# A change to a kernel

A Trainium2 kernel in Tile for eight cores. Each change is traced through the code before it is run; then its result is given, and at the end why.

## The inputs

From the reference program:

~~~python
kernel_name = 'mk_sandwich_d1_jaxref_r8_614a85'
_drawn_inputs = setup_float32
def setup_float32(seed: int=0):
    np.random.seed(seed)
    _w = jnp.asarray
    def _L0_attn_setup():
        import jax, jax.numpy as jnp
        import numpy as np
        DIM = 128
        key = jax.random.key(0)
        kx, kw = jax.random.split(key)
        x = jax.random.normal(kx, (4, 256, DIM), dtype=jnp.float32)
        W_qkv = jax.random.normal(kw, (3 * DIM, DIM), dtype=jnp.float32) * DIM ** (-0.5)
        return {'x': x, 'W_qkv': W_qkv}
    _L0_attn_in = _L0_attn_setup()
    def _L0_ffn_setup():
        import jax, jax.numpy as jnp
        import numpy as np
        D_IN, D_HID = (128, 512)
        def _ternary(key, shape):
            return jax.random.randint(key, shape, -1, 2).astype(jnp.float32)
        def _tlin(x, w, s):
            return jnp.einsum('bsi,oi->bso', x, w) * s
        key = jax.random.key(0)
        ks = jax.random.split(key, 12)
        inv = lambda fan: 1.0 / np.sqrt(fan).astype(np.float32)
        return {'x': jax.random.normal(ks[0], (4, 256, D_IN), dtype=jnp.float32), 'w1_w': _ternary(ks[1], (D_HID, D_IN)), 'w1_s': jax.random.uniform(ks[2], (D_HID,), dtype=jnp.float32) * inv(D_IN), 'w2_w': _ternary(ks[3], (D_HID, D_IN)), 'w2_s': jax.random.uniform(ks[4], (D_HID,), dtype=jnp.float32) * inv(D_IN), 'h1_w': _ternary(ks[5], (D_HID, D_HID)), 'h1_s': jax.random.uniform(ks[6], (D_HID,), dtype=jnp.float32) * inv(D_HID), 'h2_w': _ternary(ks[7], (D_HID, D_HID)), 'h2_s': jax.random.uniform(ks[8], (D_HID,), dtype=jnp.float32) * inv(D_HID), 'w3_w': _ternary(ks[9], (D_IN, D_HID)), 'w3_s': jax.random.uniform(ks[10], (D_IN,), dtype=jnp.float32) * inv(D_HID)}
    _L0_ffn_in = _L0_ffn_setup()
    _d = {'L0_attn_x': _L0_attn_in['x'], 'L0_attn_W_qkv': _L0_attn_in['W_qkv'], 'L0_ffn_w1_w': _L0_ffn_in['w1_w'], 'L0_ffn_w1_s': _L0_ffn_in['w1_s'], 'L0_ffn_w2_w': _L0_ffn_in['w2_w'], 'L0_ffn_w2_s': _L0_ffn_in['w2_s'], 'L0_ffn_h1_w': _L0_ffn_in['h1_w'], 'L0_ffn_h1_s': _L0_ffn_in['h1_s'], 'L0_ffn_h2_w': _L0_ffn_in['h2_w'], 'L0_ffn_h2_s': _L0_ffn_in['h2_s'], 'L0_ffn_w3_w': _L0_ffn_in['w3_w'], 'L0_ffn_w3_s': _L0_ffn_in['w3_s']}
    _x0 = _d['L0_attn_x']
    _d['L0_attn_x'] = jax.random.normal(jax.random.fold_in(jax.random.key(0), 1), (8, 256, 128), dtype=_x0.dtype)
    del _x0
    return _d
def setup_float32(seed=0):
    import zlib
    import numpy as np
    out = dict(_drawn_inputs(seed))
    spreads = {}
    factors = {}
    for name, (base, spread) in spreads.items():
        noise = np.random.default_rng([zlib.crc32(name.encode()), seed]).standard_normal(out[name].shape)
        drawn = base * np.exp(spread * noise) if base else spread * noise
        out[name] = jnp.asarray(drawn.astype(out[name].dtype))
    for name, factor in factors.items():
        out[name] = (out[name] * factor).astype(out[name].dtype)
    return out
def setup_inputs():
    return {k: jnp.asarray(v).astype(jnp.bfloat16) for k, v in setup_float32(0).items()}
~~~

## The kernel

This version passes the check below.

~~~python
import math
from concourse import bass, mybir
from concourse.kernels.custom_comms.operand import get_peer_info
from concourse.libnrt import PhysicalAddress
F32 = mybir.dt.float32
BF16 = mybir.dt.bfloat16
I32 = mybir.dt.int32
ALU = mybir.AluOpType
ACT = mybir.ActivationFunctionType
AX = mybir.AxisListType
ENG = mybir.EngineType
EPS = 1e-5
GROUPS = [list(range(8))]
def input_shard_spec():
    return {"L0_attn_x": (("core_a", "core_b", "hbm"), None, None)}
def kernel(tc, ins, outs):
    nc = tc.nc
    with (
        tc.sbuf_pool(name="const", bufs=1) as cp,
        tc.sbuf_pool(name="wk", bufs=2) as wk,
        tc.psum_pool(name="ps", bufs=1) as ps,
    ):
        every = cp.tile([128, 8, 256], BF16, name="every")
        with tc.manual_schedule():
            fin, ffn = attention(tc, nc, ins, cp, wk, ps)
            with tc.collective(replica_groups=GROUPS, shared_outs=[every[:]], sems=2) as cc:
                ffn()
                gather(tc, nc, cc, every, fin, outs[0])
def eps_columns():
    left = 128 * EPS
    cols = []
    for i in range(3):
        step = 2.0 ** (math.floor(math.log2(left ** 0.5)) - 7)
        e = step * math.floor(left ** 0.5 / step)
        cols.append(e)
        left -= e * e
    return cols
def root_of(arm):
    for pnc in range(8):
        pa = PhysicalAddress(arm.pa.node_id, arm.pa.rid, pnc)
        if pa.to_logical() == arm.logical - arm.logical % 8:
            return pa
    raise ValueError(arm)
def gather(tc, nc, cc, every, fin, out):
    for arm in tc.SwitchCoreId([ENG.Pool, ENG.SP], n=128):
        rank = arm.logical % 8
        root = root_of(arm)
        to = get_peer_info(arm.pa, root)
        if rank:
            for t in range(2):
                cc.remote_dma(every[:, rank, 128 * t:128 * t + 128], fin[:, t], remote_sem=cc.sems[rank // 4],
                              pid=to.peer_pid, routing_id=to.peer_routing_id, dma_engine_mask=to.peer_dma_mask)
            continue
        cc.wait_entry_barrier(synchronizes=[])
        nc.sync.dma_start(out=out[0].rearrange("(p t) d -> p t d", t=2), in_=fin[:])
        arrivals = [0, 0]
        for pnc in range(8):
            pa = PhysicalAddress(arm.pa.node_id, arm.pa.rid, pnc)
            if pa.to_logical() % 8:
                arrivals[pa.to_logical() % 8 // 4] += 2 * get_peer_info(pa, root).peer_dma_mask.bit_count()
        for g, rows in enumerate((slice(1, 4), slice(4, 8))):
            cc.wait_inc(cc.sems[g], arrivals[g], acquire=[every[:, rows]])
            nc.sync.dma_start(out=out[rows].rearrange("r (p t) d -> p r (t d)", t=2), in_=every[:, rows])
def attention(tc, nc, ins, cp, wk, ps):
    V = nc.vector
    A = nc.scalar
    T = nc.tensor
    G = nc.gpsimd
    S = nc.sync
    wqkv = ins["L0_attn_W_qkv"]
    def bank(i, shape, name, dtype=F32):
        return ps.tile(shape, dtype, name=name, tag=f"bank{i}")
    xt = cp.tile([128, 2, 128], BF16, name="xt")
    S.dma_start(out=xt[:], in_=ins["L0_attn_x"][0].rearrange("(p t) d -> p t d", t=2))
    wq = cp.tile([128, 3, 128], BF16, name="wq")
    A.dma_start(out=wq[:], in_=wqkv[:, :].rearrange("(j e) d -> e j d", j=3))
    w3 = cp.tile([128, 512], BF16, name="w3")
    A.preload_act_table_set("natural_log_exp_and_others")
    A.dma_start(out=w3[:], in_=ins["L0_ffn_w3_w"][:, :])
    wT = {n: cp.tile([128, 1 if n[0] == "w" else 4, 512], BF16, name=n + "T") for n in ("h1", "w1", "w2", "h2")}
    for n in wT:
        S.dma_start_transpose(out=wT[n][:], in_=ins[f"L0_ffn_{n}_w"][:, :])
    ones = cp.tile([128, 512], BF16, name="ones")
    V.memset(ones[:, 0:128], 1.0)
    V.memset(ones[:, 128:512], 1.0)
    epst = cp.tile([128, 1], F32, name="epst")
    V.memset(epst[:], EPS)
    vaug = cp.tile([128, 2, 132], BF16, name="vaug")
    for i, e in enumerate(eps_columns()):
        V.memset(vaug[:, :, 128 + i:129 + i], e)
    V.memset(vaug[:, :, 131:132], 1.0)
    ident = cp.tile([128, 128], BF16, name="ident")
    G.affine_select(out=ident[:], in_=ones[:, 0:128], compare_op=ALU.is_equal, fill=0.0, base=0,
                    pattern=[[-1, 128]], channel_multiplier=1)
    cen = cp.tile([128, 128], BF16, name="cen")
    V.tensor_scalar(cen[:], ident[:], -1.0 / 128, None, ALU.add)
    s3 = cp.tile([128, 1], BF16, name="s3")
    sb = {n: cp.tile([128, 512], BF16, name=n + "s") for n in wT}
    for n in wT:
        G.dma_start(out=sb[n][:], in_=ins[f"L0_ffn_{n}_s"][:].rearrange("(o c) -> o c", o=1).broadcast_to([128, 512]))
    G.dma_start(out=s3[:], in_=ins["L0_ffn_w3_s"][:].rearrange("(p c) -> p c", c=1))
    ws = {n: cp.tile(list(wT[n].shape), BF16, name=n + "w") for n in wT}
    def scale(eng, n, k):
        eng.tensor_tensor(ws[n][:, k], wT[n][:, k], sb[n][:], ALU.mult)
    wb = bank(7, [128, 512], "wb")
    def heat(n, cols=512):
        for _ in range(n):
            T.matmul(wb[:, 0:cols], ones[:, 0:128], ones[:, 0:cols], start=True, stop=True)
    mv1 = cp.tile([128, 2, 2], F32, name="mv1")
    l1 = wk.tile([128, 2], F32, name="l1")
    r1 = wk.tile([128, 2], F32, name="r1")
    st1 = [wk.tile([128, 6], F32, name="st1") for _ in range(2)]
    V.bn_stats(out=st1[0][:], in_=xt[:, 0])
    V.bn_stats(out=st1[1][:], in_=xt[:, 1])
    for t in range(2):
        V.bn_aggr(out=mv1[:, t], in_=st1[t][:])
    for t in range(2):
        A.activation(l1[:, t:t + 1], mv1[:, t, 1:2], ACT.Ln, bias=epst[:])
    for t in range(2):
        A.activation(r1[:, t:t + 1], l1[:, t:t + 1], ACT.Exp, scale=-0.5)
    negm = wk.tile([128, 2], F32, name="negm")
    V.tensor_scalar(negm[:], mv1[:, :, 0], -1.0, None, ALU.mult)
    v1e = wk.tile([128, 2], F32, name="v1e")
    V.tensor_scalar(v1e[:], mv1[:, :, 1], 1.0 + EPS, None, ALU.add)
    heat(5)
    m_ps = bank(0, [128, 128], "m_ps")
    T.matmul(m_ps[:], wq[:, 0], wq[:, 1], start=True, stop=True)
    wv_ps = bank(6, [128, 128], "wv_ps")
    T.matmul(wv_ps[:], wq[:, 2], cen[:], start=True, stop=True)
    msb = cp.tile([128, 128], BF16, name="msb")
    A.mul(msb[:], m_ps[:], 128.0 ** -0.5)
    heat(1, 512)
    heat(2, 128)
    xh = wk.tile([128, 2, 128], BF16, name="xh")
    xhT = cp.tile([128, 2, 128], BF16, name="xhT")
    tT = cp.tile([128, 2, 128], BF16, name="tT")
    for t in range(2):
        V.tensor_scalar(xh[:, t], xt[:, t], mv1[:, t, 0:1], r1[:, t:t + 1], ALU.subtract, ALU.mult)
    for t in range(2):
        xhT_ps = bank(2 + t, [128, 128], f"xhT_ps{t}", BF16)
        T.transpose(xhT_ps[:], xh[:, t], ident[:])
        (V.tensor_copy if t else A.copy)(xhT[:, t], xhT_ps[:])
    for t in range(2):
        t_ps = bank(4 + t, [128, 128], f"t_ps{t}")
        T.matmul(t_ps[:], msb[:], xhT[:, t], start=True, stop=True)
        (V.tensor_copy if t else A.copy)(tT[:, t], t_ps[:])
    heat(1, 320)
    wvT = cp.tile([128, 128], BF16, name="wvT")
    A.copy(wvT[:], wv_ps[:])
    xc = cp.tile([128, 2, 128], F32, name="xc")
    for t in range(2):
        A.activation(xc[:, t], xt[:, t], ACT.Identity, bias=negm[:, t:t + 1])
    s_ps = []
    st_ps = []
    for h in range(2):
        s_ps.append(bank(h, [128, 2, 128], f"s_ps{h}"))
        T.matmul(s_ps[h][:], tT[:, h], xhT[:], start=True, stop=True)
    v_ps = bank(6, [128, 2, 128], "v_ps")
    for t in range(2):
        T.matmul(v_ps[:, t], xhT[:, t], wvT[:], start=True, stop=True)
    for h in range(2):
        st_ps.append(bank(2 + h, [128, 2, 128], f"st_ps{h}"))
        for m in range(2):
            T.matmul(st_ps[h][:, m], xhT[:, m], tT[:, h], start=(m == 0), stop=False)
    A.copy(vaug[:, :, 0:128], v_ps[:])
    d3 = cp.tile([128, 128], BF16, name="d3")
    w3T = cp.tile([128, 4, 128], BF16, name="w3T")
    scale(G, "h1", 1)
    scale(G, "h1", 2)
    scale(G, "w1", 0)
    scale(G, "h1", 3)
    G.tensor_scalar(d3[:], cen[:], s3[:], 1.0, ALU.mult, ALU.mult)
    mx = [wk.tile([128, 1], F32, name="mx") for _ in range(2)]
    dg = [wk.tile([128, 128], BF16, name="dg") for _ in range(2)]
    for h in range(2):
        V.reduce_max(out=mx[h][:], in_=s_ps[h][:].rearrange("p a b -> p (a b)"), axis=AX.X)
    for h in range(2):
        V.tensor_scalar(dg[h][:], ident[:], mx[h][:], -1.0, ALU.mult, ALU.mult)
    scale(V, "h1", 0)
    scale(V, "w2", 0)
    pT = []
    for h in range(2):
        for m in range(2):
            T.matmul(st_ps[h][:, m], ones[:, 0:128], dg[h][:], start=False, stop=(m == 1))
        pT.append(wk.tile([128, 2, 128], BF16, name="pT"))
        A.activation(pT[h][:], st_ps[h][:], ACT.Exp)
    u = []
    ua = []
    for h in range(2):
        ua.append(bank((6, 2)[h], [128, 131], f"ua{h}"))
        u.append(bank(h, [128, 132], f"u{h}"))
        for m in range(2):
            T.matmul(ua[h][:], pT[h][:, m], vaug[:, m, 0:131], start=(m == 0), stop=(m == 1))
        for m in range(2):
            T.matmul(u[h][:], pT[h][:, m], vaug[:, m], start=(m == 0), stop=(m == 1))
    mu = wk.tile([128, 2], F32, name="mu")
    l2 = wk.tile([128, 2], F32, name="l2")
    r2 = wk.tile([128, 2], F32, name="r2")
    i2 = wk.tile([128, 2], F32, name="i2")
    q2 = wk.tile([128, 2], F32, name="q2")
    cr = wk.tile([128, 2], F32, name="cr")
    b3 = wk.tile([128, 2], F32, name="b3")
    l3 = wk.tile([128, 2], F32, name="l3")
    r3 = wk.tile([128, 2], F32, name="r3")
    hs = [slice(h, h + 1) for h in range(2)]
    for h in range(2):
        sq = wk.tile([128, 131], BF16, name="sq")
        A.activation(sq[:], ua[h][:], ACT.Square, scale=128.0 ** -0.5, accum_out=mu[:, hs[h]])
    for h in range(2):
        A.activation(l2[:, hs[h]], mu[:, hs[h]], ACT.Ln)
    for h in range(2):
        A.activation(r2[:, hs[h]], l2[:, hs[h]], ACT.Exp, scale=-0.5)
    for h in range(2):
        V.tensor_scalar(q2[:, hs[h]], u[h][:, 131:132], u[h][:, 131:132], -EPS, ALU.mult, ALU.mult)
        if h:
            V.reciprocal(out=i2[:], in_=mu[:])
        uc = wk.tile([128, 128], F32, name="uc")
        V.scalar_tensor_tensor(uc[:], u[h][:, 0:128], 2.0 / 128, xc[:, h], ALU.mult, ALU.mult, accum_out=cr[:, hs[h]])
    for h in range(2):
        V.scalar_tensor_tensor(b3[:, hs[h]], q2[:, hs[h]], i2[:, hs[h]], v1e[:, hs[h]], ALU.mult, ALU.add)
    for h in range(2):
        A.activation(l3[:, hs[h]], cr[:, hs[h]], ACT.Ln, scale=r2[:, hs[h]], bias=b3[:, hs[h]])
    for h in range(2):
        A.activation(r3[:, hs[h]], l3[:, hs[h]], ACT.Exp, scale=-0.5)
    A.preload_act_table_set("silu_and_others")
    x2c = cp.tile([128, 2, 128], BF16, name="x2c")
    for h in range(2):
        V.scalar_tensor_tensor(x2c[:, h], u[h][:, 0:128], r2[:, hs[h]], xc[:, h], ALU.mult, ALU.add)
    nT = cp.tile([128, 2, 128], BF16, name="nT")
    n = []
    heat(16, 128)
    n_ps = [bank(3, [128, 128], "n_ps0", BF16), bank(7, [128, 128], "n_ps1", BF16)]
    for t in range(2):
        xn = wk.tile([128, 128], BF16, name="xn")
        V.tensor_scalar(xn[:], x2c[:, t], r3[:, t:t + 1], None, ALU.mult)
        T.transpose(n_ps[t][:], xn[:], ident[:])
    for t in range(2):
        V.tensor_copy(nT[:, t], n_ps[t][:])
    fin = cp.tile([128, 2, 128], BF16, name="fin")
    def ffn():
        for k in range(2):
            scale(G, "h2", k)
        a1 = []
        a2 = []
        for h in range(2):
            a1.append(bank((5, 6)[h], [128, 4, 128], f"a1_{h}"))
            a2.append(bank((2, 3)[h], [128, 4, 128], f"a2_{h}"))
            for c in range(4):
                T.matmul(a1[h][:, c], ws["w1"][:, 0, 128 * c:128 * c + 128], nT[:, h], start=True, stop=True)
            for c in range(4):
                T.matmul(a2[h][:, c], ws["w2"][:, 0, 128 * c:128 * c + 128], nT[:, h], start=True, stop=True)
        x2 = cp.tile([128, 2, 128], F32, name="x2")
        for h in range(2):
            V.scalar_tensor_tensor(x2[:, h], u[h][:, 0:128], r2[:, hs[h]], xt[:, h], ALU.mult, ALU.add)
        act = []
        for h in range(2):
            hh = wk.tile([128, 4, 128], BF16, name="hh")
            sg = wk.tile([128, 4, 128], BF16, name="sg")
            for cs in ((slice(0, 1), slice(1, 2), slice(2, 4)) if h == 0 else (slice(0, 2), slice(2, 4))):
                A.activation(sg[:, cs], a1[h][:, cs], ACT.Silu)
                V.tensor_tensor(hh[:, cs], a2[h][:, cs], sg[:, cs], ALU.mult)
            act.append(hh)
        for k in range(2, 4):
            scale(V, "h2", k)
        A.preload_act_table_set("gelu_and_others")
        def hidden(w, rhs, name, banks, k_outer, middle=None):
            where = {}
            for i, lo, hi in banks:
                t = bank(i, [128, hi - lo, 128], f"{name}{lo}")
                for c in range(lo, hi):
                    where[c] = (t, c - lo, c == lo, c == hi - 1)
            order = [(k, c) for k in range(4) for c in range(4)] if k_outer else [(k, c) for c in range(4) for k in range(4)]
            for i, (k, c) in enumerate(order):
                if i == 12 and middle:
                    middle()
                t, j, first, last = where[c]
                T.matmul(t[:, j], w[:, k, 128 * c:128 * c + 128], rhs[:, k], start=(k == 0 and (first or not k_outer)),
                         stop=(k == 3 and (last or not k_outer)))
            return [(where[lo][0][:], lo, hi) for _, lo, hi in banks]
        def gelu(pieces, name):
            g = wk.tile([128, 4, 128], BF16, name=name)
            for piece, lo, hi in pieces:
                A.activation(g[:, lo:hi], piece, ACT.Gelu)
            return g
        def outp(g, y):
            for k in range(4):
                T.matmul(y[:], g[:, k], w3T[:, k], start=(k == 0), stop=(k == 3))
        g1 = []
        g2 = []
        p = hidden(ws["h1"], act[0], "b1_0", ((0, 0, 2), (1, 2, 4)), True)
        g1.append(gelu(p, "g1_0"))
        p = hidden(ws["h1"], act[1], "b1_1", ((4, 0, 2), (7, 2, 4)), True)
        g1.append(gelu(p, "g1_1"))
        p3 = bank(5, [128, 4, 128], "p3")
        for k in range(4):
            T.matmul(p3[:, k], w3[:, 128 * k:128 * k + 128], d3[:], start=True, stop=True)
        V.tensor_copy(w3T[:], p3[:])
        p = hidden(ws["h2"], g1[0], "b2_0", ((2, 0, 2), (6, 2, 4)), True)
        g2.append(gelu(p, "g2_0"))
        y = [bank(4, [128, 128], "y0"), bank(7, [128, 128], "y1")]
        p = hidden(ws["h2"], g1[1], "b2_1", ((3, 0, 1), (0, 1, 2), (1, 2, 3), (5, 3, 4)), False,
                   lambda: outp(g2[0], y[0]))
        g2.append(gelu(p, "g2_1"))
        A.preload_act_table_set("natural_log_exp_and_others")
        outp(g2[1], y[1])
        ys = []
        mv4 = wk.tile([128, 2, 2], F32, name="mv4")
        for h in range(2):
            st4 = wk.tile([128, 6], F32, name="st4")
            ysb = wk.tile([128, 128], F32, name="ysb")
            V.bn_stats(out=st4[:], in_=y[h][:])
            V.tensor_copy(ysb[:], y[h][:])
            V.bn_aggr(out=mv4[:, h], in_=st4[:])
            ys.append(ysb)
        l4 = wk.tile([128, 2], F32, name="l4")
        r4 = wk.tile([128, 2], F32, name="r4")
        A.activation(l4[:], mv4[:, :, 1], ACT.Ln, bias=epst[:])
        A.activation(r4[:], l4[:], ACT.Exp, scale=-0.5)
        for h in range(2):
            V.scalar_tensor_tensor(fin[:, h], ys[h][:], r4[:, h:h + 1], x2[:, h], ALU.mult, ALU.add)
    return fin, ffn
~~~

## The check

Each version is built for the chip and then run in the instruction-level simulator with its race detector on. The run must end, and the outputs must be finite and agree with the reference within bounds. A version can fail by a data race, a semaphore race, a deadlock, NaN or inf, wrong values, a read of memory that it has not written, or a refusal by the build. The simulator fills memory that was never written with NaN and refuses most reads of bytes that still belong to an earlier tile. Tile gives a tile its slot at its first write; tiles of one tag take their slots in the order in which the code first writes them, while other ready work may be reordered; a deadlock over slots is found when the kernel is built.

## Change 1, to the kernel above

~~~diff
--- before.py
+++ after.py
@@ -103,9 +103,9 @@
     def scale(eng, n, k):
         eng.tensor_tensor(ws[n][:, k], wT[n][:, k], sb[n][:], ALU.mult)
     wb = bank(7, [128, 512], "wb")
-    def heat(n, cols=512):
+    def heat(n, cols=512, rhs=ones):
         for _ in range(n):
-            T.matmul(wb[:, 0:cols], ones[:, 0:128], ones[:, 0:cols], start=True, stop=True)
+            T.matmul(wb[:, 0:cols], ones[:, 0:128], rhs[:, 0:cols], start=True, stop=True)
     mv1 = cp.tile([128, 2, 2], F32, name="mv1")
     l1 = wk.tile([128, 2], F32, name="l1")
     r1 = wk.tile([128, 2], F32, name="r1")
@@ -177,7 +177,6 @@
     for h in range(2):
         V.tensor_scalar(dg[h][:], ident[:], mx[h][:], -1.0, ALU.mult, ALU.mult)
     scale(V, "h1", 0)
-    scale(V, "w2", 0)
     pT = []
     for h in range(2):
         for m in range(2):
@@ -214,8 +213,10 @@
         V.tensor_scalar(q2[:, hs[h]], u[h][:, 131:132], u[h][:, 131:132], -EPS, ALU.mult, ALU.mult)
         if h:
             V.reciprocal(out=i2[:], in_=mu[:])
-        uc = wk.tile([128, 128], F32, name="uc")
+        uc = wk.tile([128, 128], BF16, name="uc")
         V.scalar_tensor_tensor(uc[:], u[h][:, 0:128], 2.0 / 128, xc[:, h], ALU.mult, ALU.mult, accum_out=cr[:, hs[h]])
+        if not h:
+            heat(15, 128, uc)
     for h in range(2):
         V.scalar_tensor_tensor(b3[:, hs[h]], q2[:, hs[h]], i2[:, hs[h]], v1e[:, hs[h]], ALU.mult, ALU.add)
     for h in range(2):
@@ -226,14 +227,18 @@
     x2c = cp.tile([128, 2, 128], BF16, name="x2c")
     for h in range(2):
         V.scalar_tensor_tensor(x2c[:, h], u[h][:, 0:128], r2[:, hs[h]], xc[:, h], ALU.mult, ALU.add)
+    x2 = cp.tile([128, 2, 128], F32, name="x2")
+    def residual(h):
+        V.scalar_tensor_tensor(x2[:, h], u[h][:, 0:128], r2[:, hs[h]], xt[:, h], ALU.mult, ALU.add)
+    residual(0)
     nT = cp.tile([128, 2, 128], BF16, name="nT")
     n = []
-    heat(16, 128)
-    n_ps = [bank(3, [128, 128], "n_ps0", BF16), bank(7, [128, 128], "n_ps1", BF16)]
+    n_ps = [bank(3, [128, 128], "n_ps0", BF16), bank(4, [128, 128], "n_ps1", BF16)]
     for t in range(2):
         xn = wk.tile([128, 128], BF16, name="xn")
         V.tensor_scalar(xn[:], x2c[:, t], r3[:, t:t + 1], None, ALU.mult)
         T.transpose(n_ps[t][:], xn[:], ident[:])
+    heat(2, 128)
     for t in range(2):
         V.tensor_copy(nT[:, t], n_ps[t][:])
     fin = cp.tile([128, 2, 128], BF16, name="fin")
@@ -249,9 +254,8 @@
                 T.matmul(a1[h][:, c], ws["w1"][:, 0, 128 * c:128 * c + 128], nT[:, h], start=True, stop=True)
             for c in range(4):
                 T.matmul(a2[h][:, c], ws["w2"][:, 0, 128 * c:128 * c + 128], nT[:, h], start=True, stop=True)
-        x2 = cp.tile([128, 2, 128], F32, name="x2")
-        for h in range(2):
-            V.scalar_tensor_tensor(x2[:, h], u[h][:, 0:128], r2[:, hs[h]], xt[:, h], ALU.mult, ALU.add)
+        scale(V, "w2", 0)
+        residual(1)
         act = []
         for h in range(2):
             hh = wk.tile([128, 4, 128], BF16, name="hh")
@@ -287,9 +291,9 @@
                 T.matmul(y[:], g[:, k], w3T[:, k], start=(k == 0), stop=(k == 3))
         g1 = []
         g2 = []
-        p = hidden(ws["h1"], act[0], "b1_0", ((0, 0, 2), (1, 2, 4)), True)
+        p = hidden(ws["h1"], act[0], "b1_0", ((4, 0, 2), (7, 2, 4)), True)
         g1.append(gelu(p, "g1_0"))
-        p = hidden(ws["h1"], act[1], "b1_1", ((4, 0, 2), (7, 2, 4)), True)
+        p = hidden(ws["h1"], act[1], "b1_1", ((0, 0, 2), (1, 2, 4)), True)
         g1.append(gelu(p, "g1_1"))
         p3 = bank(5, [128, 4, 128], "p3")
         for k in range(4):
@@ -297,8 +301,8 @@
         V.tensor_copy(w3T[:], p3[:])
         p = hidden(ws["h2"], g1[0], "b2_0", ((2, 0, 2), (6, 2, 4)), True)
         g2.append(gelu(p, "g2_0"))
-        y = [bank(4, [128, 128], "y0"), bank(7, [128, 128], "y1")]
-        p = hidden(ws["h2"], g1[1], "b2_1", ((3, 0, 1), (0, 1, 2), (1, 2, 3), (5, 3, 4)), False,
+        y = [bank(0, [128, 128], "y0"), bank(1, [128, 128], "y1")]
+        p = hidden(ws["h2"], g1[1], "b2_1", ((3, 0, 1), (4, 1, 2), (7, 2, 3), (5, 3, 4)), False,
                    lambda: outp(g2[0], y[0]))
         g2.append(gelu(p, "g2_1"))
         A.preload_act_table_set("natural_log_exp_and_others")
~~~

### Trace

1. The diff, hunk by hunk.
 - `heat` gains `rhs=ones`; its matmuls still write `wb` (tag bank7).
 - `scale(V, "w2", 0)` is removed after `scale(V, "h1", 0)`. It wrote `ws["w2"][:, 0]`.
 - `uc` becomes BF16, and `heat(15, 128, uc)` runs after the h=0 product.
 - `x2` is created before `ffn`; `residual(0)` runs there.
 - `heat(16, 128)` is removed, `n_ps1` moves from bank 7 to bank 4, and `heat(2, 128)` follows the transposes.
 - Inside `ffn`, `scale(V, "w2", 0)` and `residual(1)` stand where the `x2` loop was.
 - `b1_0` takes banks 4, 7 and `b1_1` takes banks 0, 1.
 - `y` takes banks 0, 1, and `b2_1` takes banks 3, 4, 7, 5.

2. `def heat(n, cols=512, rhs=ones)`: the default binds at the definition, and `ones` has been created above it, with both memsets covering columns 0:128 and 128:512. Earlier calls such as `heat(5)` therefore read what they read before. This closes.

3. `heat(15, 128, uc)`: is the operand legal and written? The h=0 `uc` is [128, 128] BF16 in SBUF, and `rhs[:, 0:128]` covers it exactly. Both operands are BF16 and the output is 128 fp32 columns, 512 bytes within one bank. The writer is the `V.scalar_tensor_tensor(uc[:], ...)` in the line above, so Tile orders the matmuls after it. The tag `uc` in `wk` has two slots and two tiles are made, so h=1 does not displace h=0. The statistic goes to `cr`, still F32; only the elementwise output narrows, and nothing but the warming matmuls reads it. `wb` is never read, and each warming matmul starts with `start=True`. This closes.

4. `wb` and bank 7: the old successor on that tag was `n_ps1`, and now it is `b1_0` with lo=2. First writes on the tag run `wb`, `b1_0` lo 2, then `b2_1` lo 2. The last use of `wb` in code order is `heat(2, 128)`, before `ffn()` is called, so no later access to `wb` follows the next tile's first write. No slot cycle arises.

5. Bank 4: `t_ps0`, `n_ps1`, `b1_0` lo 0, `b2_1` lo 1. `t_ps0` is read by `A.copy(tT[:, 0], ...)` long before the transpose. `n_ps1` is read by `V.tensor_copy(nT[:, 1], n_ps[1][:])` before `ffn()`. `b1_0` lo 0 is read by `gelu(p, "g1_0")` before `b2_1` is written. The chain runs forward only. The transpose output is BF16, as its tile is declared.

6. Banks 0 and 1: is `u` still live when `b1_1` lands there? `u[0]` and `u[1]` hold these banks. Their readers are the `q2`, `uc`, `x2c` lines, `residual(0)` before `ffn`, and `residual(1)` inside `ffn` ahead of the first `hidden` call. All come earlier in the code than `b1_1`. Then `y0` and `y1` follow `b1_1`, whose pieces are read by `gelu(p, "g1_1")` first. `y0` is first written in `middle()` at i == 12, after `g2_0`; the `b2_1` banks 3, 4, 7, 5 are disjoint from 0 and 1. Bank 5 goes `t_ps1`, `a1_0`, `p3`, `b2_1` lo 3, with `p3` copied to `w3T` before. Bank 3 goes `xhT_ps1`, `st_ps1`, `n_ps0`, `a2_1`, `b2_1` lo 0, with `a2_1` consumed by the `hh` products. These close.

7. `x2`: `residual(0)` writes `x2[:, 0]` and `residual(1)` writes `x2[:, 1]`. The only readers are the final `fin` products, with h = 0 and 1, after both. `r2` and `xt` exist at the first call. This closes.

8. The moved `scale(V, "w2", 0)`: who writes `ws["w2"]` before its first read? `ws = {n: cp.tile(...) for n in wT}` only creates the tile. The writing line is `eng.tensor_tensor(ws[n][:, k], wT[n][:, k], sb[n][:], ALU.mult)` with n = "w2". The other calls to `scale` name "h1" with k = 1, 2, 3 and 0, "w1" with k = 0, and "h2" with k = 0..3. None names "w2". The tile's shape is [128, 1, 512], so index 0 is all of it, and this one call is its only writer.

9. The reader is in `ffn`: `T.matmul(a2[h][:, c], ws["w2"][:, 0, 128 * c:128 * c + 128], nT[:, h], start=True, stop=True)`. Run by hand: h=0 issues a1 with c=0..3, then a2 with c=0, reading `ws["w2"][:, 0, 0:128]`; its last trip reads columns 384:512. h=1, c=0..3 reads the same four ranges again. Only after that loop ends comes `scale(V, "w2", 0)`, indented at the function's level and not in the loop. All eight reads precede the only write.

10. Could Tile place the write first all the same? Dependencies are recorded from the accesses as the code traces them: a read followed by a write of the same bytes is a write-after-read, which holds the write behind the read. Moreover the tile gets its slot at its first write, so at the first a2 matmul it has none, and no earlier write exists for the matmul to wait on. Reordering cannot turn this into a read-after-write. `cp` has one buffer per tag and the tile is made once, so no earlier copy of the scaled weights sits there either. The suspicion stands: the stationary operand of a2 is memory never written.

11. Weighing. The banks, the `uc` warming and the split residual all close. The moved scale is certain on every schedule, because the first a2 matmul, h=0, c=0, reads `ws["w2"]` before anything has filled it. NaN in a2 and then in `hh` would only be a consequence; the read itself is met first. A refusal or a cycle over the slot at build is the less likely form. The forecast is a read of unwritten memory.

Verdict before the run: it reads memory that it has not written, or goes out of bounds (chance of passing: 2 in 100).

### Result

The version read memory that it had not written, or went out of bounds.

~~~text
concourse.bass_interp.WorkerFailure: Worker process crashed during simulation: 1 (exit code 1), 2 (exit code 1), 3 (exit code 1), 4 (exit code 1), 5 (exit code 1), 6 (exit code 1), 7 (exit code 1), 8 (exit code 1)
Worker 1 raised RuntimeError: Attempt to read data for sbuf tensor w2w_147 (id: 26) accessed memory that's uninitialized
(The other workers' errors are in this exception's `raised`, and on stderr.)
~~~

## Trying a fix

Steps 8 to 10 found this fault. The message's w2w_147 (id: 26) is the SBUF tile `ws["w2"]`, named "w2w". Workers 1 to 8 all crashed; the quoted RuntimeError is worker 1's. The repair moves the only write ahead of the a2 matmuls, still inside `ffn`.

~~~diff
--- before.py
+++ after.py
@@ -246,4 +246,5 @@
         for k in range(2):
             scale(G, "h2", k)
+        scale(V, "w2", 0)
         a1 = []
         a2 = []
@@ -255,5 +256,4 @@
             for c in range(4):
                 T.matmul(a2[h][:, c], ws["w2"][:, 0, 128 * c:128 * c + 128], nT[:, h], start=True, stop=True)
-        scale(V, "w2", 0)
         residual(1)
         act = []
~~~

The one Vector product fills all 512 columns of `ws["w2"]` before the eight a2 matmuls are traced, so each of them waits for it. Its inputs `wT["w2"]` and `sb["w2"]` are loaded far earlier, and it needs no PSUM bank or new tile. What remains is a second fault in the bank moves or the BF16 `uc` that the first one hid; their slot chains run forward and nothing but warming reads `uc`, so a pass is likely. Chance of passing: 93 in 100.

The patched version passed the check.

The run confirms that one write of `ws["w2"]` traced before its reads cures the fault; the patched version was not run on a chip. It adds only the order that the data need, and Vector's own sequence stays as the change had it: the `nT` copies, the product, `residual(1)`. Nothing of the change is given up. The line's former place after `scale(V, "h1", 0)` would also serve. The bank moves were run only together, so no run tests one of them by itself.

## Why change 1 failed

Tile takes its dependencies from the accesses in traced order: a read traced before a write holds the write behind it, and no later write can serve it. Before the change, the call after `scale(V, "h1", 0)` stood ahead of `ffn()` and so ahead of every a2 matmul.

By the code, a chip would be harmed too: the a2 matmuls would take whatever bytes lay in that SBUF region as weights, and `hh` and what is computed from it would be wrong unless those bytes happened to hold the scaled weights (not run).

The trace in hindsight. The forecast was right. Steps 8 and 9 decided it, and they hold. The result settles the doubt that step 11 left between a refused read and a failure at build: the kernel built and the simulator stopped at the read. The patched version keeps the bank moves, the `uc` warming and the split residual of steps 3 to 7, so together they pass this check; that says nothing about a chip.

To carry over. When a call that fills a tile is moved in a Tile kernel, list every writer of that tile by name and check that the bytes of each read are still written by calls traced before it, since Tile orders a later write behind the read.
